# A change to a kernel

A Trainium2 kernel in raw Bass. Each change is traced through the code before it is run; then its result is given, and at the end why.

## The inputs

From the reference program:

~~~python
kernel_name = 'mk_gnn_resnorm_d2_gnn_r16_1a518b'
~~~

The reference program's inputs, by name, type and shape:

~~~text
x: float32 [6250, 128]
src: int32 [106250]
dst: int32 [106250]
edge_attr_32: float32 [106250, 32]
edge_type_2: int32 [106250]
edge_type_8: int32 [106250]
edge_weight: float32 [106250]
L0_gnn_Wq: float32 [128, 128]
L0_gnn_Wk: float32 [128, 128]
L0_gnn_Wv: float32 [128, 128]
L0_gnn_rel_q: float32 [2, 128]
L0_gnn_rel_k: float32 [2, 128]
L0_gnn_rel_v: float32 [2, 128]
L0_gnn_Wt: float32 [32, 128]
L0_gnn_bt: float32 [128]
L0_gnn_Wd1: float32 [2, 64]
L0_gnn_bd1: float32 [64]
L0_gnn_Wd2: float32 [64, 8]
L0_gnn_bd2: float32 [8]
L0_gnn_decay_scale: float32 [8]
L0_gnn_c_mag: float32 []
L0_gnn_hyp_beta: float32 [8]
L0_gnn_logit_alpha: float32 [8]
L0_gnn_Wo: float32 [128, 128]
L0_gnn_bo: float32 [128]
L0_gnn_g1: float32 [128]
L0_gnn_be1: float32 [128]
L0_gnn_g2: float32 [128]
L0_gnn_be2: float32 [128]
L0_gnn_Wf1: float32 [128, 512]
L0_gnn_bf1: float32 [512]
L0_gnn_Wf2: float32 [512, 128]
L0_gnn_bf2: float32 [128]
L1_gnn_task_embedding: float32 [128]
L1_gnn_W_src: float32 [128, 128]
L1_gnn_b_src: float32 [128]
L1_gnn_W_dst: float32 [128, 128]
L1_gnn_b_dst: float32 [128]
L1_gnn_edge_emb: float32 [8, 128]
L1_gnn_att: float32 [4, 32]
L1_gnn_W_out: float32 [128, 128]
L1_gnn_b_out: float32 [128]
L1_gnn_norm_w: float32 [128]
L1_gnn_norm_b: float32 [128]
L1_gnn_W_film: float32 [128, 256]
L1_gnn_b_film: float32 [256]
~~~

## The kernel

This version passes the check below. Parts that the changes do not touch are left out, as marked.

~~~python
import math
from contextlib import ExitStack
import numpy as np
import concourse.bass as bass
from concourse import mybir
F32 = mybir.dt.float32
BF16 = mybir.dt.bfloat16
I32 = mybir.dt.int32
ALU = mybir.AluOpType
ACT = mybir.ActivationFunctionType
AX = mybir.AxisListType
ET = mybir.EngineType
P = 128
D = 128
# ... lines 15 to 17 left out
QS = 4
GROUPS = 4
BIG = 1e30
H0, H1 = 8, 4
# ... lines 22 to 24 left out
R_FIRST, R_LAST = 120, 121
LQ = 8
RQ = 16
JB = 3
W0, W1 = D + H0, D + H1
R0 = 3 * D + H0
LQ0, RQ0, LAG0, NQN = 4, 12, 7, 2
GB = 4
TG = 16
RB = 32
class Mark:
    def __init__(self, sem, per, credit=0):
        self.sem, self.per, self.credit = sem, per, credit
# ... lines 38 to 40 left out
    def __init__(self, eng, sem, base=0):
        self.eng, self.sem, self.base, self.n = eng, sem, base, 0
    def did(self, ins):
        self.n += 1
        ins.then_inc(self.sem, 1)
# ... lines 46 to 50 left out
def apart(eng, passed):
    eng.sem_inc(passed, 1)
# ... lines 53 to 85 left out
class Kept:
    def __init__(self, nc, ctx, io, sz):
        self.io, self.sz = io, sz
        S, nbp = sz.steps, sz.nbp
        def sb(name, shape, dt=F32):
            return ctx.enter_context(nc.sbuf_tensor(name, shape, dt))
        self.tile_block = sb("tile_block", [2, S], I32)
        self.iden = sb("iden", [P, P])
# ... lines 94 to 102 left out
        self.apart = sb("apart", [P, sz.joins])
        self.big = sb("big", [P, max(3 * nbp * W1, nbp * (256 + W0))])
        self.qm = self.big[:, 0:nbp * 256].rearrange("p (b c) -> p b c", c=256)
# ... lines 106 to 116 left out
        self.passed = ctx.enter_context(nc.semaphore("passed"))
# ... lines 118 to 152 left out
def stage(nc, ctx, prefix, retired=None):
    def sb(name, shape, dt=F32):
        return ctx.enter_context(nc.sbuf_tensor(f"{prefix}_{name}", shape, dt))
    def pb(name, shape, dt=F32):
        return ctx.enter_context(nc.psum_tensor(f"{prefix}_{name}", shape, dt))
    def sem(name):
        s = ctx.enter_context(nc.semaphore(f"{prefix}_{name}"))
        if retired is not None:
            retired.append(s.num)
        return s
    return sb, pb, sem
# ... lines 164 to 178 left out
def prepare(nc, k, ctx):
    io, sz = k.io, k.sz
    T, S, NB = sz.tiles, sz.steps, sz.nb
    C = S // P if S % P == 0 else S // P + 1
    sb, pb, sem = stage(nc, ctx, "pre", k.retired)
# ... lines 184 to 215 left out
    loaded, ident, vec, vdone, pool, sched, late, act_s = (sem(n) for n in (
# ... lines 217 to 241 left out
    def schedule_out(sp):
        sp.wait_ge(vdone, 1)
        full, rest = S // P, S % P
# ... lines 245 to 259 left out
    def on_gpsimd(pl, more):
        nc.gpsimd.memset(k.iden[:, :], 0.0).then_inc(ident, 1)
# ... lines 262 to 264 left out
        pl.wait_ge(ident, 2)
# ... lines 266 to 268 left out
        pl.wait_ge(typed, 2)
        nc.gpsimd.partition_all_reduce(tall[:, :], tmax[:, :], P, bass.bass_isa.ReduceOp.max).then_inc(pool, 1)
# ... lines 271 to 275 left out
        V = nc.vector
# ... lines 277 to 335 left out
def edge_rows(nc, k, ctx, both_i, bno, scheduled, banks):
    io, sz = k.io, k.sz
    S = sz.steps
    C = S // P
    NX = sz.joins
    sb, pb, sem = stage(nc, ctx, "er", k.retired)
# ... lines 342 to 369 left out
    vec, edge_major, ent_out, rows_done, ends_in, sched2, out, sched2_out, turned, kept, numbered = (sem(m) for m in (
        "vec", "edge_major", "ent_out", "rows_done", "ends_in", "sched2", "out", "sched2_out", "turned", "kept", "numbered"))
    emptied = sem("emptied")
    def on_gpsimd(pl):
        pl.wait_ge(scheduled, 1)
        for c in range(C):
            nc.gpsimd.indirect_dma_start(
                meta[:, c, :], None, io["meta"],
                bass.IndirectOffsetOnAxis(ap=both_i[:, 0, c:c + 1], axis=0)).then_inc(k.meta_in, 16)
        nc.gpsimd.iota(no_i[:, :], pattern=[[0, 1]], base=0, channel_multiplier=1).then_inc(numbered, 1)
        pl.wait_ge(k.meta_in, 16 * C)
    def on_vector(dve):
        V = nc.vector
# ... lines 383 to 455 left out
    def on_tensor(pe):
# ... lines 457 to 493 left out
def tables0(nc, k, ctx):
# ... lines 495 to 500 left out
    XT, FT = 6, 4
    sb, pb, sem = stage(nc, ctx, "tab", k.retired)
    qm = k.qm
# ... lines 504 to 516 left out
    feat = [cut([RB + 5, QS * P]) for u in range(FT)]
    hid = [[cut([P, QS * P]) for a in range(2)] for u in range(2)]
    th = [sb(f"th{u}", [P, P]) for u in range(2)]
    decay = [cut([P, P]) for u in range(FT)]
# ... lines 521 to 528 left out
    vec, toact, fract, prepared, spread_w = (sem(m) for m in ("vec", "toact", "fract", "prepared", "spread_w"))
# ... lines 530 to 551 left out
    def on_sync(sp):
        sp.dma_start(qm[BN:P, :, :], bc(k.d_typerows, 1, NBP)).then_inc(type_rows_in, 16)
# ... lines 554 to 579 left out
    def first_gpsimd(pl):
        for u in range(FT):
            nc.gpsimd.memset(feat[u], 1.0).then_inc(prepared, 1)
    def on_gpsimd(pl):
        pl.wait_ge(toact, 1)
        for c in range(C):
            last = min((c + 1) * (P // TG), NGR)
            for u in range(FT):
                pl.wait_ge(decay_out[u], 16 * ((last + FT - 1 - u) // FT))
            if c >= 2:
                pl.wait_ge(step_out[c % 2], 16 * (c // 2))
            apart(pl, k.passed)
            nc.gpsimd.indirect_dma_start(
                by_step[c % 2], None, k.d_tile_decay[0:last * TG, :],
                bass.IndirectOffsetOnAxis(ap=k.step_tile[:, c:c + 1], axis=0)).then_inc(k.decays_in[c % 2], 16)
    def first_vector(dve):
        V = nc.vector
# ... lines 597 to 608 left out
        V = nc.vector
# ... lines 610 to 636 left out
        V = nc.vector
# ... lines 638 to 652 left out
    def rows(dve, emptied):
        V = nc.vector
# ... lines 655 to 666 left out
    def on_scalar(act, typet_out, emptied):
        A = nc.scalar
        def load(j):
# ... lines 670 to 673 left out
            for a in range(2):
                t0 = j * TG + a * (TG // 2)
                if m == TG:
                    act.dma_start(feat[u][a:a + RB + 1:RB, :].bitcast(I32), io["meta"][t0:t0 + TG // 2, 4 * P:5 * P]).then_inc(feat_in[u], 16)
                    act.dma_start(feat[u][2 + a:3 + a + RB:RB, :], k.d_typet[t0:t0 + TG // 2, :]).then_inc(feat_in[u], 16)
                    continue
                for p in range(2):
                    w = min(QS, m - a * (TG // 2) - p * QS)
                    if w > 0:
                        o, t = p * RB, t0 + p * QS
                        act.dma_start(feat[u][o + a:o + a + 1, 0:w * P].bitcast(I32), io["meta"][t:t + w, 4 * P:5 * P]).then_inc(feat_in[u], 16)
                        act.dma_start(feat[u][o + 2 + a:o + 3 + a, 0:w * P], k.d_typet[t:t + w, :]).then_inc(feat_in[u], 16)
# ... lines 686 to 700 left out
        for j in range(NGR):
# ... lines 702 to 705 left out
            for b in blocks(j):
# ... lines 707 to 709 left out
                A.copy(qm[0:BN, b, 0:D], pq[b % 2][0:BN, 0:D]).then_inc(q_kept, 1)
# ... lines 711 to 719 left out
            A.activation(decay[j % FT], th[j % 2][:, :], ACT.Exp, scale=dsv[:, :]).then_inc(done, 1)
# ... lines 721 to 730 left out
    def on_tensor(pe, edges, edge_major):
        M = nc.tensor.matmul
# ... lines 733 to 767 left out
    return dict(early=early, weights=weights, sync=on_sync, first_gpsimd=first_gpsimd, gpsimd=on_gpsimd, first_vector=first_vector, norms=norms, scales=scales,
                rows=rows, scalar=on_scalar, tensor=on_tensor, banks=[*pq, *pkv])
def front(nc, k):
    with ExitStack() as ctx:
# ... lines 772 to 775 left out
        with nc.Block() as block:
# ... lines 777 to 791 left out
            def _(dve):
# ... lines 793 to 797 left out
                tab["rows"](dve, er["emptied"])
# ... lines 799 to 805 left out
def load_steps(nc, k, eng, which, s0, quads):
# ... lines 807 to 809 left out
    _, vals = nc.values_load_multi_w_load_instructions(
        k.tile_block[which:which + 1, bass.ds(s0, n)], engines=(eng,), min_val=0,
        max_val=(k.sz.nb if which else k.sz.tiles) - 1, skip_runtime_bounds_check_because="clamped where it is worked out")
    return vals
def nth0(i, c, per=1, plus=0):
    v = c * per + plus
    return v if i is None else i * (RQ0 * per) + v
def edges0(nc, k):
    io, sz = k.io, k.sz
    NBP, S, T = sz.nbp, sz.steps, sz.tiles
    W = W0
# ... lines 821 to 825 left out
    GS = LQ0 * QS
    BQ = 1
    with ExitStack() as ctx:
        sb, pb, sem = stage(nc, ctx, "e0", k.retired)
        qm, acc = k.qm, k.acc0
        rows = Carve(k.pair)([P, RQ0 * QS, R0])
        node = [sb(f"node{u}", [P, NQN * QS * P], BF16) for u in range(3)]
        gate = [sb(f"gate{u}", [P, P + 1]) for u in range(3)]
        decay = [sb(f"decay{u}", [P, P]) for u in range(3)]
        feat = [sb(f"feat{u}", [P, P]) for u in range(6)]
        idx = [sb(f"idx{u}", [P, GS], I32) for u in range(3)]
        oht = [sb(f"oht{u}", [P, QS * P]) for u in range(3)]
        oh = [sb(f"oh{u}", [P, QS, R_LAST + 1]) for u in range(2)]
        bound = [sb(f"bound{u}", [P, BQ * QS, W]) for u in range(3)]
        lg = [sb(f"lg{u}", [P, H0, GS]) for u in range(3)]
        d2 = [sb(f"d2{u}", [P, GS]) for u in range(3)]
        dist = sb("dist", [P, GS])
        far = sb("far", [P, H0, GS])
        scaled_l = sb("scaled_l", [P, P])
        fwd = sb("fwd", [P, P])
        top = [sb(f"top{u}", [P, P]) for u in range(2)]
# ... lines 847 to 858 stand in the diff
        feat_in = [sem(f"feat_in{u}") for u in range(6)]
        rows_in = k.gathered0
        oht_built, times, queries, points = sem("oht_built"), sem("times"), sem("queries"), sem("points")
        multiplied, squared = sem("multiplied"), sem("squared")
        rooted, leveled, turned, maxed, exps = sem("rooted"), sem("leveled"), sem("turned"), sem("maxed"), sem("exps")
        back, spread, scaled, sums, evicted, added = (sem(m) for m in (
            "back", "spread", "scaled", "sums", "evicted", "added"))
        vec = sem("vec")
        def live(i, c):
            return i is not None or 0 <= c < sz.quads
        def group(i, c, per=1, plus=0):
            v = c // LQ0 * per + plus
            return v if i is None else i * (RQ0 // LQ0 * per) + v
        def slot(i, c, ring, per):
            v = per * (c // ring + 1)
            return v if i is None else i * (RQ0 // ring * per) + v
        def quads(i, c0, emit):
            for c in range(c0, c0 + (RQ0 if c0 else HEAD)):
                emit(i, c)
        def whole(eng, emit):
# ... lines 879 to 883 left out
        with nc.Block() as block:
            @block.sync
            def _(sp):
                tiles = {}
                def load_group(i, c):
# ... lines 889 to 892 left out
                    sp.dma_start(gate[u][:, :], k.d_gate[bass.ds(g * GS, GS), :].unsqueeze(0).broadcast_to([H0, GS, P + 1]))\
                        .then_inc(group_in[u], 16)
                    sp.dma_start(decay[u][:, :], k.d_decay[bass.ds(g * GS, GS), :].rearrange("t (h e) -> h t e", h=H0))\
                        .then_inc(group_in[u], 16)
                def load_node(i, c):
                    u = c // NQN % 3
                    if i is not None or c >= 3 * NQN:
                        sp.wait_ge(oht_built, nth0(i, c - 2 * NQN))
                    g = c // NQN if i is None else i * (RQ0 // NQN) + c // NQN
                    for d, a, b in ((k.d_node, 0, BN), (k.d_type2, BN, P)):
                        rows_of = d.rearrange("(g s) e -> g (s e)", s=NQN * QS)[bass.ds(g, 1), :]
                        sp.dma_start(node[u][a:b, :], rows_of.broadcast_to([b - a, NQN * QS * P])).then_inc(node_in[u], 16)
                def load_feat(i, c):
                    if c % 4 == 1 or c == 0:
                        tiles["of"] = load_steps(nc, k, ET.SP, 0, nth0(i, c, QS), 4 if c else 1)
                    if i is not None or c >= 6:
                        sp.wait_ge(times, nth0(i, c - 5))
                    for t in range(2):
                        j = (c - 1) % 4 * QS + t if c else t
                        sp.dma_start(feat[c % 6][t * TE_ROWS:(t + 1) * TE_ROWS, :],
                                     io["edge_attr"][bass.ds(tiles["of"][j], 1), :, :].rearrange("a r e -> (a r) e"))\
# ... lines 914 to 922 left out
                for t in range(QS):
                    sp.dma_start(wbd[t * TE_ROWS:(t + 1) * TE_ROWS, t, :], io["L0_gnn_Wt"]).then_inc(weights_in, 16)
                load_group(None, 0)
                for d, w in ((k.d_bound0, W0), (k.d_bound1, W1)):
                    for c0, c1 in ((0, P - 24), (P - 24, w)):
                        sp.dma_start(d[sz.quads * QS:S, :, c0:c1].rearrange("s k w -> (s k) w"),
                                     k.iden[0:2 * (S - sz.quads * QS), 24:24 + c1 - c0]).then_inc(zeroed, 16)
# ... lines 930 to 935 left out
                chunks = sz.quads // BQ
# ... lines 937 to 939 left out
            def _(pl):
                def gather(i, c):
                    if c % LQ0 == 0:
                        pl.wait_ge(idx_in, group(i, c, 1, 1))
                    if i is not None or c >= RQ0:
                        pl.wait_ge(sums, nth0(i, c - RQ0 + 1, 2))
                    apart(pl, k.passed)
                    for t in range(QS):
                        nc.gpsimd.indirect_dma_start(
                            rows[:, c % RQ0 * QS + t, 0:3 * D], None, k.d_table0,
                            bass.IndirectOffsetOnAxis(ap=idx[c // LQ0 % 3][:, c % LQ0 * QS + t:c % LQ0 * QS + t + 1], axis=0))\
                            .then_inc(rows_in[c % RQ0], 16)
                quads(None, 0, gather)
                with pl.Fori(0, NITER) as i:
                    quads(i, HEAD, gather)
                for c in range(TAIL, sz.quads):
                    gather(None, c)
            @block.vector
            def _(dve):
                V = nc.vector
                v = Chain(dve, vec)
                V.memset(wbd[:, :, :], 0.0).then_inc(ready, 1)
                v.did(V.memset(acc, 0.0))
                count = {"base": v.n}
                def transposed_onehot(i, c):
# ... lines 965 to 967 left out
                    if i is not None or c >= 3:
                        dve.wait_ge(points, nth0(i, c - 2))
                    q = c % NQN * QS * P
                    V.tensor_scalar(oht[c % 3][:, :], node[u][:, q:q + QS * P], k.part[:, :], None, ALU.is_equal)\
                        .then_inc(oht_built, 1)
                def emit(i, c):
                    w, a = c - LAG0, c - LAG0 - 2
                    v = Chain(dve, vec, count["base"] if i is None else i * PER + count["base"])
                    r = c % RQ0 * QS
                    key = rows[:, r:r + QS, 0:D]
                    if live(i, a) and (a % 4 == 3 or a == 0):
                        count["blocks"] = load_steps(nc, k, ET.DVE, 1, nth0(i, a, QS), 4 if a % 4 == 3 else 3)
                    def add(t):
                        if not live(i, a):
                            return
                        if t == 0:
                            dve.wait_ge(evicted, nth0(i, a + 1, 2))
                        to = acc[:, bass.ds(count["blocks"][((a - 3) % 4 if a >= 3 else a) * QS + t], 1), :]
                        v.settle(but=1 if live(i, c) and t < 3 else 0)
                        last = V.tensor_tensor(to, to, bound[a // BQ % 3][0:BN, a % BQ * QS + t, :].unsqueeze(1), ALU.add)
                        v.did(last)
                    m = c - LQ0
                    leveling = c % LQ0 == 0 and live(i, m)
                    m1 = c - 1 - LQ0
                    maxing = c % LQ0 == 1 and live(i, m1)
# ... lines 993 to 1004 stand in the diff
                        dve.sem_inc(multiplied, 1)
                        mine = lg[c // LQ0 % 3][:, :, c % LQ0 * QS:c % LQ0 * QS + QS]
                        v.did(V.tensor_reduce(mine.rearrange("p h t -> p t h"),
                                              key.rearrange("p t (h d) -> p t h d", h=H0), AX.X, ALU.add))
                    if live(i, c + 2):
                        transposed_onehot(i, c + 2)
                    add(2)
                    if live(i, w):
                        if i is not None or w >= 2:
                            dve.wait_ge(sums, nth0(i, w - 1, 2))
                        V.tensor_tensor(oh[w % 2][:, :, :], bc(k.iota[:, 0:R_LAST + 1], 1, QS),
                                        bc(k.code[:, bass.ds(nth0(i, w, QS), QS)], 2, R_LAST + 1), ALU.is_equal)
                    if leveling:
                        u = m // LQ0 % 3
                        dve.wait_ge(rooted, group(i, m, 1, 1))
                        v.did(V.tensor_tensor(far[:, :, :], bc(k.heads[:, 1, :], 2, GS), bc(dist[:, :], 1, H0), ALU.mult))
                    if maxing:
# ... lines 1022 to 1028 stand in the diff
                        r = w % RQ0 * QS
                        val = rows[:, r:r + QS, 2 * D:3 * D].rearrange("p t (h d) -> p t h d", h=H0)
                        V.tensor_tensor(val, val, bc(rows[:, r:r + QS, 3 * D:R0], 3, D // H0), ALU.mult).then_inc(scaled, 1)
                    if leveling:
                        v.settle()
                        v.did(V.tensor_tensor(lg[u][:, :, :], lg[u][:, :, :], far[:, :, :], ALU.add))
                        v.settle()
                        dve.sem_inc(leveled, 1)
                    if maxing:
                        v.settle()
                        v.did(V.tensor_tensor_scan(fwd[:, :], gate[u][:, 0:P], scaled_l[:, :], -3 * BIG, ALU.add, ALU.max))
                    add(3)
                    if maxing:
# ... lines 1042 to 1049 left out
                        V.tensor_tensor(below[:, :], scaled_l[:, :], mine[:, :], ALU.subtract).then_inc(maxed, 1)
# ... lines 1051 to 1056 left out
                for j in range(k.sz.joins):
                    if j % 16 == 0:
                        tiles = load_joins(nc, k, ET.DVE, 0, j, k.sz.etiles)
                    V.tensor_scalar(k.apart[:, j:j + 1], k.joinf[:, j:j + 1], k.entry[:, bass.ds(tiles[j % 16], 1)], None, ALU.subtract)
# ... lines 1061 to 1069 left out
            def _(act):
                A = nc.scalar
                def index(i, c):
# ... lines 1073 to 1075 left out
                    A.copy(idx[c // LQ0 % 3][:, :], k.index0[:, bass.ds(nth0(i, c, QS), GS)]).then_inc(idx_in, 1)
                tiles = {}
                def load_feat(i, c):
                    if c % 4 == 1 or c == 0:
                        tiles["of"] = load_steps(nc, k, ET.Activation, 0, nth0(i, c, QS), 4 if c else 1)
                    if i is not None or c >= 6:
                        act.wait_ge(times, nth0(i, c - 5))
                    for t in range(2, QS):
                        j = (c - 1) % 4 * QS + t if c else t
                        act.dma_start(feat[c % 6][t * TE_ROWS:(t + 1) * TE_ROWS, :],
                                      io["edge_attr"][bass.ds(tiles["of"][j], 1), :, :].rearrange("a r e -> (a r) e"))\
                            .then_inc(feat_in[c % 6], 16)
                def emit(i, c):
                    w, m1 = c - LAG0 - 1, c - 3 - LQ0
                    if c % LQ0 == 1 and live(i, c - 1 + 2 * LQ0):
                        index(i, c - 1 + 2 * LQ0)
# ... lines 1092 to 1098 stand in the diff
                            if h == 0 and w % BQ == 0 and (i is not None or w >= 3 * BQ):
                                act.wait_ge(added, nth0(i, w - 2 * BQ))
# ... lines 1101 to 1107 stand in the diff
                                      bound[w % 3][R_FIRST:R_LAST + 1, :, :]).then_inc(bound_out[w % 3], 16)
                    if live(i, c):
                        act.wait_ge(points, nth0(i, c + 1))
                        for t in range(QS):
                            last = A.activation(p_m[c % 2][:, t, :], p_m[c % 2][:, t, :], ACT.Square,
                                                accum_out=d2[c // LQ0 % 3][:, c % LQ0 * QS + t:c % LQ0 * QS + t + 1])
                        last.then_inc(squared, 1)
                    if live(i, c + 5):
                        load_feat(i, c + 5)
                    if c % LQ0 == LQ0 - 1 and live(i, c - LQ0 + 1):
                        act.wait_ge(squared, nth0(i, c + 1) if live(i, c) else sz.quads)
# ... lines 1119 to 1121 left out
                    if c % LQ0 == 1 and live(i, c - 1 - LQ0):
                        g = c - 1 - LQ0
                        act.wait_ge(maxed, group(i, g, 1, 1))
                        if i is not None or g >= LQ0:
                            act.wait_ge(back, group(i, g))
                        A.activation(ext[:, :], below[:, :], ACT.Exp).then_inc(exps, 1)
                        A.copy(k.tops[:, bass.ds(group(i, g), 1), :], top[g // LQ0 % 2][:, 0:P:P - 1].unsqueeze(1)).then_inc(kept, 1)
# ... lines 1129 to 1133 left out
            @block.tensor
            def _(pe):
                M = nc.tensor.matmul
                held = {}
                pe.wait_ge(weights_in, 16 * QS)
                def edge(i, c):
                    if c % 4 == 1 or c == 0:
                        held["blocks"] = load_steps(nc, k, ET.PE, 1, nth0(i, c, QS), 4 if c else 1)
# ... lines 1142 to 1154 stand in the diff
                        pe.wait_ge(squared, nth0(i, c - 1))
                    m = p_m[c % 2]
                    M(m[:, :, :], k.iden[:, :], rows[:, r:r + QS, D:2 * D], start=True, stop=False)
                    for t in range(QS):
                        last = M(m[:, t, :], oht[c % 3][:, t * P:(t + 1) * P], qm[:, bass.ds(of[t], 1), D:2 * D],
                                 start=False, stop=(t == QS - 1))
                    last.then_inc(points, 1)
                def emit(i, c):
                    w = c - LAG0 - 1
                    if live(i, w):
                        pe.wait_ge(scaled, nth0(i, w + 1))
                        for h in range(2):
# ... lines 1167 to 1173 stand in the diff
                        edge(i, c + 1)
# ... lines 1175 to 1188 stand in the diff
    def __init__(self, nc, k, ctx):
        self.io, self.k = k.io, k
        NBP = k.sz.nbp
        sb, pb, sem = stage(nc, ctx, "w0")
        self.cols = sb("cols", [P, 8])
        self.wo = sb("wo", [P, D])
        self.wf1 = sb("wf1", [P, FF])
        self.wf2 = sb("wf2", [P, FF // P, D])
# ... lines 1197 to 1222 left out
def nodes0(nc, k, w):
# ... lines 1224 to 1228 left out
    with ExitStack() as ctx:
        sb, pb, sem = stage(nc, ctx, "n0", k.retired)
# ... lines 1231 to 1255 left out
        folded, bias_summed, biased, vec = sem("folded"), sem("bias_summed"), sem("biased"), sem("vec")
# ... lines 1257 to 1275 left out
        with nc.Block() as block:
            @block.sync
            def _(sp):
# ... lines 1279 to 1282 left out
                for t, (b, n) in enumerate(groups):
                    u = t % 2
                    rows = slice(b * BN, (b + n) * BN)
                    sp.wait_ge(x1_made, done(t, "block"))
                    sp.dma_start(k.d_x1[rows, :].rearrange("(b p) d -> p b d", p=BN), x1[u][:, 0:n, :]).then_inc(x1_out[u], 16)
                    sp.wait_ge(rows_made, done(t, "block"))
                    sp.dma_start(k.d_table1[rows, :].rearrange("(b p) d -> p b d", p=BN), srow[u][:, 0:n, :]).then_inc(rows_out[u], 16)
# ... lines 1290 to 1294 left out
            def _(dve):
                V = nc.vector
                v = Chain(dve, vec)
                def norm(t):
# ... lines 1299 to 1301 left out
                    V.tensor_tensor(ag[t % 2][:, 0:n, :].rearrange("p b (h d) -> p b h d", h=H0),
                                    num[:, b:b + n, :].rearrange("p b (h d) -> p b h d", h=H0),
                                    bc(rd[:, b:b + n, :], 3, D // H0), ALU.mult).then_inc(normed, 1)
# ... lines 1305 to 1372 left out
            def _(act):
                A = nc.scalar
                for it in range(NGR + 3):
                    if at(it):
# ... lines 1377 to 1379 left out
                        A.copy(agt[:, 0:cols(it)], p_a[:, 0:cols(it)]).then_inc(lifted, 1)
# ... lines 1381 to 1434 left out
            def _(pe):
                M = nc.tensor.matmul
# ... lines 1437 to 1446 left out
                for it in range(NGR + 3):
# ... lines 1448 to 1461 left out
                    if at(it - 1):
# ... lines 1463 to 1465 left out
                        for c in range(NC):
                            if t * NC + c >= 2:
                                pe.wait_ge(gelled, t * NC + c - 1)
                            M(p_f[c % 2][:, 0:m], wf1g[:, c * P:(c + 1) * P], h[t % 2][:, 0:m], start=True, stop=True).then_inc(fed, 1)
                    if at(it):
# ... lines 1471 to 1476 left out
                        M(p_y1[:, 0:m], woc[:, :], agt[:, 0:m], start=False, stop=True).then_inc(summed1, 1)
# ... lines 1478 to 1490 left out
                    if at(it):
# ... lines 1492 to 1497 left out
                        M(p_v[:, 0:m], mean[:, :], sq1[:, 0:m], start=True, stop=True).then_inc(var1, 1)
# ... lines 1499 to 1508 left out
                    if at(it - 2):
# ... lines 1510 to 1517 left out
                        M(p_y3[:, 0:m], cg2[:, :], n2[:, 0:m], start=False, stop=True).then_inc(summed3, 1)
                    if at(it - 1):
# ... lines 1520 to 1526 left out
                        M(p_v[:, 0:m], mean[:, :], sq2[:, 0:m], start=True, stop=True).then_inc(var2, 1)
# ... lines 1528 to 1530 left out
def edges1(nc, k):
    io, sz = k.io, k.sz
    NBP, S = sz.nbp, sz.steps
    W = W1
# ... lines 1535 to 1538 left out
    with ExitStack() as ctx:
        sb, pb, sem = stage(nc, ctx, "e1", k.retired)
# ... lines 1541 to 1543 left out
        rows = cut([P, RQ * QS, W])
        bound = [cut([P, 4 * QS, W]) for u in range(2)]
# ... lines 1546 to 1549 left out
        oht = [sb(f"oht{u}", [P, QS * P]) for u in range(4)]
        oh = [sb(f"oh{u}", [P, QS, R_LAST + 1]) for u in range(2)]
        prod = sb("prod", [P, QS, D])
        lg = [sb(f"lg{u}", [P, H1, LQ * QS]) for u in range(2)]
# ... lines 1554 to 1556 left out
        ext = sb("ext", [P, P])
        p_x = [pb(f"p_x{u}", [P, QS, 256]) for u in range(2)]
        p_r = [pb(f"p_r{u}", [P, 2, 256]) for u in range(2)]
        p_l = pb("p_l", [P, 512])[:, 0:P]
        p_e = pb("p_e", [P, 512])[:, 0:P]
# ... lines 1562 to 1567 left out
        turned, maxed, exps, back, spread = sem("turned"), sem("maxed"), sem("exps"), sem("back"), sem("spread")
        sums, evicted, added = sem("sums"), sem("evicted"), sem("added")
        kept, bound_out = sem("kept"), [sem(f"bound_out{u}") for u in range(2)]
        vec = sem("vec")
# ... lines 1572 to 1583 left out
        with nc.Block() as block:
# ... lines 1585 to 1610 left out
            def _(pl):
                def gather(i, c):
                    if c % LQ == 0:
                        pl.wait_ge(idx_in, c // LQ + 1 if i is None else i * 2 + (c // LQ + 1))
                    if i is not None or c >= RQ:
                        pl.wait_ge(sums, nth(i, c - RQ + 1, 2))
# ... lines 1617 to 1629 left out
            def _(dve):
# ... lines 1631 to 1637 left out
                def transposed_onehot(i, c):
# ... lines 1639 to 1644 left out
                    V.tensor_scalar(oht[c % 4][:, :], node[u][:, q:q + QS * P], k.part[:, :], None, ALU.is_equal).then_inc(oht_built, 1)
                counted = {}
                def emit(i, c):
# ... lines 1648 to 1666 left out
                    if live(i, w):
                        if w % LQ == 0:
                            dve.wait_ge(spread, w // LQ + 1 if i is None else i * 2 + (w // LQ + 1))
                        r = slice(w % RQ * QS, w % RQ * QS + QS)
                        val = rows[:, r, 0:D].rearrange("p t (h d) -> p t h d", h=H1)
                        V.tensor_tensor(val, val, bc(rows[:, r, D:W], 3, D // H1), ALU.mult).then_inc(scaled, 1)
                    if live(i, c):
                        v.settle()
                        V.tensor_tensor(mine.rearrange("p h t -> p t h"), mine.rearrange("p h t -> p t h"),
                                        p_x[c % 2][:, :, D:W], ALU.add).then_inc(x_read, 1)
                    def add(t):
                        if not live(i, a):
                            return
                        if t == 0:
                            dve.wait_ge(evicted, nth(i, a + 1, 2))
# ... lines 1682 to 1704 left out
                    if maxing:
                        if i is not None or m >= LQ:
                            dve.wait_ge(exps, m // LQ if i is None else i * 2 + m // LQ)
                        V.tensor_tensor(below[:, :], p_l[:, :], top[u][:, :], ALU.subtract).then_inc(maxed, 1)
# ... lines 1709 to 1726 left out
            def _(act):
                A = nc.scalar
                def index(i, c):
# ... lines 1730 to 1733 left out
                    A.copy(idx[u][:, :], index1[:, bass.ds(nth(i, c, QS), LQ * QS)]).then_inc(idx_in, 1)
                def emit(i, c):
# ... lines 1736 to 1738 left out
                    if c % LQ == 1 and live(i, c - 1 - LQ):
                        m = c - 1 - LQ
                        act.wait_ge(back, m // LQ + 1 if i is None else i * 2 + (m // LQ + 1))
                        r0 = m % RQ * QS
                        A.copy(rows[:, r0:r0 + LQ * QS, D:W], p_e[:, :].rearrange("p (h t) -> p t h", h=H1)).then_inc(spread, 1)
                    if live(i, w):
                        for h in range(2):
# ... lines 1746 to 1751 left out
                            A.copy(bound[w // 4 % 2][0:R_LAST + 1, t:t + 2, :], p_r[h][0:R_LAST + 1, :, 0:W]).then_inc(evicted, 1)
                        if w % 4 == 3 or not live(i, w + 1):
                            n = w % 4 + 1
                            act.wait_ge(evicted, nth(i, w + 1, 2))
                            act.dma_start(k.d_bound1[bass.ds(nth(i, w - n + 1, QS), n * QS), :, :].rearrange("s k w -> k s w"),
                                          bound[w // 4 % 2][R_FIRST:R_LAST + 1, 0:n * QS, :]).then_inc(bound_out[w // 4 % 2], 16)
                    if c % LQ == 0 and live(i, m):
                        act.wait_ge(maxed, m // LQ + 1 if i is None else i * 2 + (m // LQ + 1))
                        if i is not None or m >= LQ:
                            act.wait_ge(back, m // LQ if i is None else i * 2 + m // LQ)
                        A.activation(ext[:, :], below[:, :], ACT.Exp).then_inc(exps, 1)
# ... lines 1763 to 1768 left out
            def _(pe):
                M = nc.tensor.matmul
# ... lines 1771 to 1786 left out
                def emit(i, c):
# ... lines 1788 to 1794 left out
                    if c % LQ == 1 and live(i, c - 1 - LQ):
                        m = c - 1 - LQ
                        pe.wait_ge(exps, m // LQ + 1 if i is None else i * 2 + (m // LQ + 1))
                        if i is not None or m >= LQ:
                            pe.wait_ge(spread, m // LQ if i is None else i * 2 + m // LQ)
                        nc.tensor.transpose(p_e[:, :], ext[:, :], k.iden[:, :]).then_inc(back, 1)
                    if live(i, w):
                        pe.wait_ge(scaled, nth(i, w + 1))
                        for h in range(2):
                            if i is not None or w >= 1:
                                pe.wait_ge(evicted, nth(i, w, 2, h - 1))
# ... lines 1806 to 1817 left out
def join_tiles(nc, k, H, W, LS, d_bound, acc, tag, bring=None):
    sz = k.sz
    S, TE, NJ = sz.steps, sz.etiles, sz.joins
    L = 2 * S
    NG = S // LS
    PB = LS // 4
    with ExitStack() as ctx:
        sb, pb, sem = stage(nc, ctx, f"jt{tag}", k.retired)
# ... lines 1826 to 1833 left out
        halves = [cut([P, NJ // 2, BN]), sb("oh", [P, NJ - NJ // 2, BN])]
        p_line = pb("p_line", [H, 4, 512])
        p_w = pb("p_w", [P, 512])
        p_r = [pb(f"p_r{u}", [P, 512]) for u in range(3)]
        ids_in, parts_in, vec, lined, below, exps, turned, shared, built, sums = (sem(m) for m in (
            "ids_in", "parts_in", "vec", "lined", "below", "exps", "turned", "shared", "built", "sums"))
        adds = {}
        def oh(j):
# ... lines 1842 to 1844 left out
        with nc.Block() as block:
# ... lines 1846 to 1858 left out
            def _(dve):
# ... lines 1860 to 1865 left out
                for b in range(4):
                    dve.wait_ge(lined, b + 1)
                    line = p_line[:, b, 0:PB * 2 * NG].rearrange("h (t g k) -> h t g k", g=NG, k=2)
                    of = slice(b * PB, (b + 1) * PB)
# ... lines 1870 to 1897 left out
            def _(pe):
# ... lines 1899 to 1908 left out
                for j in range(NJ):
                    if j % 16 == 0:
                        tiles = load_joins(nc, k, ET.PE, 0, j, TE)
                    if j % JB == 0:
                        pe.wait_ge(built, j + JB)
                        if j >= 3 * JB:
                            pe.wait_ge(vec, adds["from"] + (j - 2 * JB))
# ... lines 1916 to 1919 left out
class Weights1:
    def __init__(self, nc, k, ctx):
        self.io, self.k = k.io, k
        NBP = k.sz.nbp
        sb, pb, sem = stage(nc, ctx, "w1")
# ... lines 1925 to 1947 left out
def nodes1(nc, k, w):
    io, sz = k.io, k.sz
    NBP = sz.nbp
    W = D + H1
    groups = [(b, min(GB, sz.nb - b)) for b in range(0, sz.nb, GB)]
    NGR = len(groups)
    NF = sz.n // BN
    rest = sz.n - NF * BN
    out = io["out"]
    with ExitStack() as ctx:
        sb, pb, sem = stage(nc, ctx, "n1", k.retired)
# ... lines 1959 to 1973 left out
        p_t = [pb(f"p_t{u}", [P, 512]) for u in range(2)]
        p_m = [pb(f"p_m{u}", [P, GB, D]) for u in range(2)]
        p_g = pb("p_g", [P, 512])
        tb, film_mm, toact, th, folded, vec = (sem(m) for m in ("tb", "film_mm", "toact", "th", "folded", "vec"))
# ... lines 1978 to 1984 left out
        with nc.Block() as block:
            @block.sync
            def _(sp):
                n_sent = [0, 0]
                for t, (b, n) in enumerate(groups):
# ... lines 1990 to 1996 left out
                    if full < n and rest:
                        sp.dma_start(out[NF * BN:sz.n, :], fin[u][0:rest, full, :]).then_inc(sent[u], 16)
# ... lines 1999 to 2002 left out
            def _(pl):
                pl.wait_ge(folded, 1)
                for t, (b, n) in enumerate(groups):
                    u = t % 2
                    if t >= 2:
                        pl.wait_ge(y_made, t - 1)
# ... lines 2009 to 2201 left out
~~~

## The check

Each version is built for the chip and then run in the instruction-level simulator with its race detector on. The run must end, and the outputs must be finite and agree with the reference within bounds. A version can fail by a data race, a semaphore race, a deadlock, NaN or inf, wrong values, a read of memory that it has not written, or a refusal by the build. The simulator fills memory that was never written with NaN and refuses most reads of bytes that still belong to an earlier tile.

## Change 1, to the kernel above

~~~diff
--- before.py
+++ after.py
@@ -847,12 +847,12 @@
         below = sb("below", [P, P])
         ext = sb("ext", [P, P])
         wbd = sb("wbd", [P, QS, D])
-        p_t = pb("p_t", [P, QS, D])
-        p_q = pb("p_q", [P, QS, D])
+        p_t = [pb(f"p_t{u}", [P, QS, D]) for u in range(2)]
+        p_q = [pb(f"p_q{u}", [P, QS, D]) for u in range(2)]
         p_m = [pb(f"p_m{u}", [P, QS, D]) for u in range(2)]
-        p_r = [pb(f"p_r{u}", [P, 2, 256]) for u in range(2)]
-        p_l = pb("p_l", [P, 512])
-        p_e = pb("p_e", [P, 512])
+        last_banks = [pb(f"p_r{u}", [P, 512]) for u in range(2)]
+        p_r = [b[:, 0:2 * W].rearrange("p (s w) -> p s w", w=W) for b in last_banks]
+        p_l, p_e = (b[:, 3 * P:4 * P] for b in last_banks)
         weights_in, ready, idx_in = sem("weights_in"), sem("ready"), sem("idx_in")
         node_in, group_in, bound_out = ([sem(f"{m}{u}") for u in range(3)] for m in ("node_in", "group_in", "bound_out"))
         kept, zeroed = sem("kept"), sem("zeroed")
@@ -993,12 +993,12 @@
                     if live(i, c):
                         dve.wait_ge(rows_in[c % RQ0], slot(i, c, RQ0, 16 * QS))
                         dve.wait_ge(times, nth0(i, c + 1))
-                        v.did(V.tensor_tensor(key, key, p_t[:, :, :], ALU.add))
+                        v.did(V.tensor_tensor(key, key, p_t[c % 2][:, :, :], ALU.add))
                     add(0)
                     if live(i, c):
                         v.settle(but=1 if live(i, a) else 0)
                         dve.wait_ge(queries, nth0(i, c + 1))
-                        v.did(V.tensor_tensor(key, key, p_q[:, :, :], ALU.mult))
+                        v.did(V.tensor_tensor(key, key, p_q[c % 2][:, :, :], ALU.mult))
                     add(1)
                     if live(i, c):
                         v.settle(but=1 if live(i, a) else 0)
@@ -1022,7 +1022,7 @@
                         u = m1 // LQ0 % 3
                         dve.wait_ge(turned, group(i, m1, 1, 1))
                         dve.wait_ge(group_in[u], slot(i, m1, RQ0, 16 * 2))
-                        v.did(V.tensor_tensor(scaled_l[:, :], p_l[:, 0:P], decay[u][:, :], ALU.mult))
+                        v.did(V.tensor_tensor(scaled_l[:, :], p_l, decay[u][:, :], ALU.mult))
                     if live(i, w):
                         if w % LQ0 == 0:
                             dve.wait_ge(spread, group(i, w, 1, 1))
@@ -1092,7 +1092,7 @@
                     if c % LQ0 == 3 and live(i, m1):
                         act.wait_ge(back, group(i, m1, 1, 1))
                         r = m1 % RQ0 * QS
-                        A.copy(rows[:, r:r + GS, 3 * D:R0], p_e[:, 0:P].rearrange("p (h t) -> p t h", h=H0)).then_inc(spread, 1)
+                        A.copy(rows[:, r:r + GS, 3 * D:R0], p_e.rearrange("p (h t) -> p t h", h=H0)).then_inc(spread, 1)
                     if live(i, w):
                         for h in range(2):
                             act.wait_ge(sums, nth0(i, w, 2, h + 1))
@@ -1101,7 +1101,7 @@
                                 n = w // BQ // 3
                                 act.wait_ge(bound_out[w // BQ % 3], 16 * n if i is None else i * (RQ0 // BQ // 3 * 16) + 16 * n)
                             t = w % BQ * QS + 2 * h
-                            A.copy(bound[w // BQ % 3][0:R_LAST + 1, t:t + 2, :], p_r[h][0:R_LAST + 1, :, 0:W]).then_inc(evicted, 1)
+                            A.copy(bound[w // BQ % 3][0:R_LAST + 1, t:t + 2, :], p_r[h][0:R_LAST + 1, :, :]).then_inc(evicted, 1)
                     if live(i, w):
                         act.wait_ge(evicted, nth0(i, w + 1, 2))
                         act.dma_start(k.d_bound0[bass.ds(nth0(i, w, QS), QS), :, :].rearrange("s k w -> k s w"),
@@ -1142,13 +1142,13 @@
                     of = [held["blocks"][(c - 1) % 4 * QS + t if c else t] for t in range(QS)]
                     r = c % RQ0 * QS
                     pe.wait_ge(feat_in[c % 6], slot(i, c, 6, 16 * QS))
-                    if i is not None or c >= 1:
-                        pe.wait_ge(multiplied, nth0(i, c))
-                    M(p_t[:, :, :].rearrange("p t d -> p (t d)"), feat[c % 6][:, :], wbd[:, :, :].rearrange("p t d -> p (t d)"),
+                    if i is not None or c >= 2:
+                        pe.wait_ge(multiplied, nth0(i, c - 1))
+                    M(p_t[c % 2][:, :, :].rearrange("p t d -> p (t d)"), feat[c % 6][:, :], wbd[:, :, :].rearrange("p t d -> p (t d)"),
                       start=True, stop=True).then_inc(times, 1)
                     pe.wait_ge(oht_built, nth0(i, c + 1))
                     for t in range(QS):
-                        last = M(p_q[:, t, :], oht[c % 3][:, t * P:(t + 1) * P], qm[:, bass.ds(of[t], 1), 0:D], start=True, stop=True)
+                        last = M(p_q[c % 2][:, t, :], oht[c % 3][:, t * P:(t + 1) * P], qm[:, bass.ds(of[t], 1), 0:D], start=True, stop=True)
                     last.then_inc(queries, 1)
                     pe.wait_ge(rows_in[c % RQ0], slot(i, c, RQ0, 16 * QS))
                     if i is not None or c >= 2:
@@ -1167,7 +1167,7 @@
                             if i is not None or w >= 1:
                                 pe.wait_ge(evicted, nth0(i, w, 2, h - 1))
                             for t in range(2 * h, 2 * h + 2):
-                                last = M(p_r[h][0:R_LAST + 1, t - 2 * h, 0:W], oh[w % 2][:, t, :],
+                                last = M(p_r[h][0:R_LAST + 1, t - 2 * h, :], oh[w % 2][:, t, :],
                                          rows[:, w % RQ0 * QS + t, 2 * D:R0], start=True, stop=True)
                             last.then_inc(sums, 1)
                     if live(i, c + 1):
@@ -1175,14 +1175,14 @@
                     if c % LQ0 == 0 and live(i, c - LQ0):
                         g = c - LQ0
                         pe.wait_ge(leveled, group(i, g, 1, 1))
-                        nc.tensor.transpose(p_l[:, 0:P], lg[g // LQ0 % 3][:, :, :].rearrange("p h t -> p (h t)"), k.iden[:, :])\
+                        nc.tensor.transpose(p_l, lg[g // LQ0 % 3][:, :, :].rearrange("p h t -> p (h t)"), k.iden[:, :])\
                             .then_inc(turned, 1)
                     if c % LQ0 == 2 and live(i, c - 2 - LQ0):
                         g = c - 2 - LQ0
                         pe.wait_ge(exps, group(i, g, 1, 1))
                         if i is not None or g >= LQ0:
                             pe.wait_ge(spread, group(i, g))
-                        nc.tensor.transpose(p_e[:, 0:P], ext[:, :], k.iden[:, :]).then_inc(back, 1)
+                        nc.tensor.transpose(p_e, ext[:, :], k.iden[:, :]).then_inc(back, 1)
                 edge(None, 0)
                 whole(pe, emit)
 class Weights0:
~~~

### Trace

1. The hunks, in order.
- Allocation: `p_t` and `p_q` become two tensors each. `p_r[h]` becomes columns `0:2 * W` of `last_banks[h]`, and `p_l`, `p_e` become columns `3 * P:4 * P` of `last_banks[0]` and `last_banks[1]`.
- DVE `emit`: the add and the multiply on `key` read `p_t[c % 2]` and `p_q[c % 2]`.
- DVE `maxing`: `scaled_l` reads the new `p_l`.
- ACT: the `spread` copy reads the new `p_e`.
- ACT: the `evicted` copy reads `p_r[h][0:R_LAST + 1, :, :]`.
- PE `edge`: the wait on `multiplied` drops from `nth0(i, c)` to `nth0(i, c - 1)` and starts at c = 2; matmuls write `p_t[c % 2]`, `p_q[c % 2]`.
- PE `emit`: the `sums` matmuls write `p_r[h][0:R_LAST + 1, t - 2 * h, :]`.
- PE: the two transposes write the new `p_l` and `p_e`.

2. Does PSUM hold it? `[P, QS, D]` fp32 is 4 × 128 × 4 = 2048 bytes, one bank. Before: `p_t` 1, `p_q` 1, `p_m` 2, `p_r` 2, `p_l` 1, `p_e` 1, eight banks. After: 2 + 2 + 2 + 2, eight banks, 16384 bytes of 16384 per partition. It fits exactly.

3. Shapes. W = W0 = 136. `p_r[h]` is `[P, 2, 136]` over columns 0 to 271, bytes 0 to 1087. `p_l` and `p_e` take columns 384 to 511, bytes 1536 to 2047. No bytes overlap. The matmul's moving operand `2 * D:R0` is columns 256 to 391, 136 wide, equal to the output slice. The copy moves `[122, 2, 136]` into `bound[...][0:R_LAST + 1, t:t + 2, :]`, the same shape. The transposes write 128 columns within one bank. Readers are DVE and ACT, both with PSUM access, and each DVE instruction has one PSUM input. Every reader follows its writer through `times`, `queries`, `sums`, `turned` or `back`.

4. Is the looser `multiplied` wait enough for `p_t`? `edge(c)` overwrites the slot last used by quad c − 2. DVE raises `multiplied` once per live quad, so it reaches c − 1 after quad c − 2. For c = 0 and 1 both slots are fresh. For c = 2 the wait is for 1: quad 0, slot 0. For c = 7 it is for 6: quad 5, slot 1. In the loop RQ0 = 12 is even, so `c % 2` keeps its parity across trips, and `nth0(i, c - 1)` = 12i + c − 1 counts the same way. The last quad obeys the same formula. `dve.sem_inc(multiplied, 1)` stands after `v.settle(but=1 if live(i, a) else 0)`, where the one instruction spared is `add(1)`, issued after the multiply. The body of `settle` is left out. By the call's arguments it covers both reads.

5. `p_q[c % 2]` is written later in the same `edge`, behind the same wait on the PE queue, so step 4 closes it as well. Its four `start=True` matmuls use disjoint columns and none accumulates.

6. What else leaned on the old wait? `feat[c % 6]` is reloaded after `times` reaches c − 5, `oht[c % 3]` is rebuilt after `points` reaches c − 2, and `p_m[c % 2]` waits on `squared`. Each has its own semaphore. PE reads `rows[..., D:2 * D]` while DVE writes columns `0:D`, different bytes.

7. Written-bits. A transpose into `p_l` clears bits over the bank that holds `p_r[0]`, data untouched. Every `sums` matmul has `start=True, stop=True` and overwrites, so no partial sum is lost.

8. Bank sharing. The Trainium skill, "PSUM — Partial Sum Buffer", states that two different engines on one bank and quadrant at once collide, on disjoint columns too, and reads against reads included. Bank `last_banks[0]` now has PE writes of `p_r[0]` and `p_l`, ACT reads of `p_r[0]`, and DVE reads of `p_l`. Partitions 0 to 121 and 0 to 127 both touch all four quadrants. Each cross-engine pair needs an order.

9. First use of `p_l`. PE `emit(4)` has w = 4 − 7 − 1 = −4, not live, and transposes group 0. DVE `emit(5)` reads it after `turned` reaches 1. No `p_r` access exists yet, since the first is w = 0 at c = 8. This trip is clean.

10. PE `emit(8)`: w = 0. It writes `p_r[0]` (`sums` = 1), `p_r[1]` (`sums` = 2), runs `edge(9)`, then transposes group 1 into `p_l`. ACT `emit(8)` waits `sums` ≥ 1 and copies `p_r[0]`, raising `evicted` to 1. Is that copy ordered before the transpose? The waits on PE between them:
- `feat_in[3]` for quad 9: issued by ACT in `emit(4)`.
- `multiplied` ≥ 8: DVE `emit(7)`.
- `oht_built` ≥ 10: DVE `emit(7)`.
- `squared` ≥ 8: ACT `emit(7)`, before the copy.
- `leveled` ≥ 2: DVE `emit(8)`, after `rooted` ≥ 2, whose lines are left out but sit under `c % LQ0 == LQ0 - 1`, ACT `emit(7)`.
DVE waits on `evicted` in `add(0)` with a = c − 9, which is −1 at c = 8, not live. PE waits on `evicted` for w = 1 only in `emit(9)`. So no chain leads from the copy to the transpose. The reverse chain is missing too: the copy waits only on `sums`. The pair is unordered in one bank.

11. Later trips. At c = 12, w = 4: the copy of `p_r[0]` raises `evicted` to 9. DVE `emit(12)` has a = 3 and waits for 8, one short. The same gap recurs at every c divisible by 4 while w is live.

12. The DVE read of `p_l` at c = 9. `add(0)` with a = 0 waits `evicted` ≥ 2, so the copies of w = 0 precede it. PE's write of `p_r[0]` for w = 1 waits `scaled` ≥ 2, raised in DVE `emit(8)`, where w = 8 − 7 = 1, and `evicted` ≥ 1. It follows the transpose that releases the DVE read, and nothing orders the two. ACT's copy for w = 1 is equally free against that read.

13. Bank `last_banks[1]`. PE `emit(10)` writes `p_r[1]` for w = 2 (`sums` = 6), then transposes into `p_e` after `exps` ≥ 2 and `spread` ≥ 1. `exps` reaches 2 in ACT `emit(9)`, and `squared` ≥ 10 for `edge(11)` also comes from `emit(9)`. ACT's copy of `p_r[1]` for w = 2 is in `emit(10)`, unordered against the transpose. ACT's read of `p_e` in `emit(11)` meets PE's write of `p_r[1]` for w = 3, which waits only `evicted` ≥ 6.

14. Weighing. Space, shapes and the double buffering close in steps 2 to 7, and no wait became unsatisfiable. The missing order at c = 8 is structural and holds on every schedule: ACT reading `p_r[0]` against PE writing `p_l`. The pairs at c = 9, 10 and 11 follow. The bytes are disjoint, so the finding rests on the bank rule of step 8 being applied by the detector. The expected first failure is a PSUM bank conflict in `last_banks[0]` of `edges0`.

Verdict before the run: it fails with a data race (chance of passing: 12 in 100).

### Result

The version failed with a data race.

~~~text
PsumBankConflict: PSUM bank conflict (core 0): PE WRITE(e0_p_r0) and the earlier Activation READ(e0_p_r0) both use PSUM bank 6, partitions 0-31, and nothing orders them: the earlier instruction is Activation instruction #600 and engine PE is only synchronized with Activation instructions through #599.
Prior Instruction I-10073 : ACT TensorCopy wait:S[e0_sums]>=1 out=[dt.float32@e0_bound0_set:[[544, 122], [1, 272]]] in=[dt.float32@e0_p_r0_set:[[512, 122], [1, 272]]]  update:S[e0_evicted]++1
Current Instruction I-12623 :  PE Matmult wait:S[e0_leveled]>=2 out=[dt.float32@e0_p_r0_set+384:[[512, 128], [1, 128]]] in=[dt.float32@iden_set:[[128, 128], [1, 128]], dt.float32@e0_lg1_set:[[128, 128], [1, 128]]] start_tensor_calc=True stop_tensor_calc=True is_transpose=True tile_size=(128, 128) tile_position=(0, 0)  update:S[e0_turned]++1
~~~

## Trying a fix

Step 10 found it: ACT's copy of `e0_p_r0` (`e0_sums`>=1) and PE's transpose at +384 (`e0_leveled`>=2) share bank 6, unordered; PE knows Activation only through #599, not #600. Steps 12 and 13 give the other pairs. PE, writer of both views, can wait for each reader.

~~~diff
--- before.py
+++ after.py
@@ -1164,4 +1164,8 @@
                     if live(i, w):
                         pe.wait_ge(scaled, nth0(i, w + 1))
+                        if c % LQ0 == 1 and live(i, c - 1 - LQ0):
+                            pe.wait_ge(maxed, group(i, c - 1 - LQ0, 1, 1))
+                        if c % LQ0 == 3 and live(i, c - 3 - LQ0):
+                            pe.wait_ge(spread, group(i, c - 3 - LQ0, 1, 1))
                         for h in range(2):
                             if i is not None or w >= 1:
@@ -1176,4 +1180,6 @@
                         g = c - LQ0
                         pe.wait_ge(leveled, group(i, g, 1, 1))
+                        if live(i, w):
+                            pe.wait_ge(evicted, nth0(i, w, 2, 1))
                         nc.tensor.transpose(p_l, lg[g // LQ0 % 3][:, :, :].rearrange("p h t -> p (h t)"), k.iden[:, :])\
                             .then_inc(turned, 1)
@@ -1181,4 +1187,6 @@
                         g = c - 2 - LQ0
                         pe.wait_ge(exps, group(i, g, 1, 1))
+                        if live(i, w):
+                            pe.wait_ge(evicted, nth0(i, w, 2, 2))
                         if i is not None or g >= LQ0:
                             pe.wait_ge(spread, group(i, g))
~~~

Each transpose now follows the `evicted` copy from its bank, and the next `sums` matmuls follow the read of `p_l` (by `maxed`) or `p_e` (by `spread`). The later ACT copy inherits that order through `sums`. The new risk is a deadlock, but the awaited DVE and ACT work needs only PE work already issued, and `live` guards a partial last group. Left-out DVE waits before `maxed` remain a small risk. Chance of passing: 87 in 100.

The patched version passed the check.

The run confirms that the four waits end the conflict and cause no deadlock; the patched version was not run on a chip. They cure the fault: each pair in the two banks that lacked an order gains one, and the doubled `p_t` and `p_q` stay. Some overlap between PE and the readers is given up. The `spread` wait also holds h = 0, which writes only `p_r[0]`; it could stand before h = 1. No run tested a wait alone.

## Why change 1 failed

The deciding rule is in the Trainium skill, "PSUM — Partial Sum Buffer": two engines may not use one bank and quadrant at once, even on disjoint columns.

Before the change the same `sums` and `leveled` waits sufficed, because `p_l = pb("p_l", [P, 512])` and `p_e = pb("p_e", [P, 512])` had a bank each. On a chip an overlap would raise the collision error and can corrupt the copied sums (not run).

The trace in hindsight. Step 10 decided it. Two lists of waits are incomplete. Step 10 omits PE's wait on `rows_in` for quad 9, which does not depend on the copy. It also names only ACT as the issuer behind `feat_in[3]`: SP's `load_feat` issues the parts for t = 0 and 1, after its own wait on `times`, and that wait does not depend on the copy either. Step 11 says that the gap recurs at every c divisible by 4 while w is live, but the transpose into `p_l` also needs `live(i, c - LQ0)`, so the gap is absent in the last trips, where w is live and that group is not. Step 13 says the write of `p_r[1]` for w = 3 waits only on `evicted` ≥ 6, yet it also waits on `scaled` ≥ 4, raised in DVE `emit(10)`, which does not order it against ACT's read of `p_e`. The result settles the doubt of step 14: the detector applies the bank rule to disjoint bytes. Step 4 rested on the left-out body of `settle`, and step 10 placed the left-out `rooted` increment in ACT `emit(7)`, which fits "through #599". The further pairs of steps 12 and 13, at c = 9, 10 and 11, were not reached in the failing run. The patched version orders them too, so its pass does not show that each would have been reported.

To carry over. When a change packs two PSUM tensors into one bank, list every engine that touches either one and find a semaphore chain for each cross-engine pair that touches the same quadrant, trip by trip. Disjoint columns within the same quadrants give no protection.
